# A change to a kernel

A Trainium2 kernel in Tile for eight cores. Each change is traced through the code before it is run; then its result is given, and at the end why.

## The inputs

From the reference program:

~~~python
kernel_name = 'mk_adaln_d2_jaxref_r8_e86b7f'
~~~

The reference program's inputs, by name, type and shape, before any split over the cores:

~~~text
L0_attn_x: bfloat16 [8, 1024, 128]
L0_attn_Wq: bfloat16 [512, 128]
L0_attn_Wk: bfloat16 [512, 128]
L0_attn_Wv: bfloat16 [1024, 128]
L0_ffn_w_q: bfloat16 [128, 2048]
L0_ffn_bn_gamma: bfloat16 [2048]
L0_ffn_bn_beta: bfloat16 [2048]
L0_ffn_keys: bfloat16 [8, 32, 2, 128]
L0_ffn_down_embed: bfloat16 [1024, 128]
L0_ffn_up_embed: bfloat16 [1024, 128]
L0_c: bfloat16 [8, 128]
L0_wmod: bfloat16 [128, 768]
L1_attn_W_qkva: bfloat16 [384, 128]
L1_attn_gamma: bfloat16 [128]
L1_ffn_W_r: bfloat16 [128, 128]
L1_ffn_W_k: bfloat16 [128, 128]
L1_ffn_W_v: bfloat16 [128, 128]
L1_ffn_mu_r: bfloat16 [128]
L1_ffn_mu_k: bfloat16 [128]
L1_c: bfloat16 [8, 128]
L1_wmod: bfloat16 [128, 768]
~~~

## The kernel

This version passes the check below.

~~~python
import concourse.bass as bass
import concourse.tile as tile
from concourse import mybir
from concourse.masks import make_identity
FT = mybir.ActivationFunctionType
OP = mybir.AluOpType
AX = mybir.AxisListType
ET = mybir.EngineType
f32 = mybir.dt.float32
bf16 = mybir.dt.bfloat16
f16 = mybir.dt.float16
i32 = mybir.dt.int32
PSUM = bass.MemoryType.PSUM
ALL = [list(range(8))]
LN_EXP = "natural_log_exp_and_others"
def input_shard_spec():
    core = ("core_a", "core_b", "hbm")
    return {
        "L0_attn_x": (core, None, None),
        "L0_c": (core, None),
        "L1_c": (core, None),
    }
def kernel(tc: tile.TileContext, ins: dict, outs: list) -> None:
    nc = tc.nc
    V, S, G, P = nc.vector, nc.scalar, nc.gpsimd, nc.tensor
    out = outs[0]
    with (
        tc.tile_pool(name="const", bufs=1) as cp,
        tc.tile_pool(name="work", bufs=2) as wp,
        tc.tile_pool(name="psA", bufs=2, space=PSUM) as psA,
        tc.tile_pool(name="psB", bufs=1, space=PSUM) as psB,
        tc.tile_pool(name="psC", bufs=3, space=PSUM) as psC,
    ):
        def T(shape, dt, name, tag=None):
            return cp.tile(shape, dt, name=name, tag=tag or name)
        def W(shape, dt, name, bufs=2):
            return wp.tile(shape, dt, name=name, bufs=bufs)
        def A(shape=(128, 1024), dt=f32):
            return psA.tile(list(shape), dt, name="pA")
        def B(shape=(128, 512), dt=f32):
            return psB.tile(list(shape), dt, name="pB")
        def C(shape=(128, 512), dt=f32):
            return psC.tile(list(shape), dt, name="pC")
        turn = [0]
        def BC(shape=(128, 512), dt=f32):
            turn[0] += 1
            return (B, C)[turn[0] % 2](shape, dt)
        def load(name, shape, src, eng):
            t = T(shape, bf16, name)
            eng.dma_start(out=t[:], in_=src)
            return t
        def flat(ap):
            return ap.rearrange("p a b -> p (a b)")
        def mid(ap, shape):
            return ap.unsqueeze(1).to_broadcast(shape)
        sy, sc_, gp = nc.sync, nc.scalar, nc.gpsimd
        x = load("x", [128, 8, 128], ins["L0_attn_x"][0].rearrange("(c p u) d -> p c u d", p=128, u=2), sy)
        c0 = load("c0", [128, 1], ins["L0_c"].rearrange("a k -> k a"), sc_)
        wm0 = load("wm0", [128, 768], ins["L0_wmod"][:, :], sc_)
        wq = load("wq", [128, 4, 128], ins["L0_attn_Wq"].rearrange("(g p) d -> p g d", p=128), sy)
        wk = load("wk", [128, 4, 128], ins["L0_attn_Wk"].rearrange("(g p) d -> p g d", p=128), sy)
        wv = load("wv", [128, 8, 128], ins["L0_attn_Wv"].rearrange("(g p) d -> p g d", p=128), sc_)
        S.preload_act_table_set(LN_EXP)
        ident = T([128, 128], bf16, "ident")
        make_identity(nc, ident[:])
        fq = load("fq", [128, 2048], ins["L0_ffn_w_q"][:, :], sy)
        dn = load("dn", [128, 8, 128], ins["L0_ffn_down_embed"].rearrange("(c p) d -> p c d", p=128), sy)
        keys = load("keys", [32, 8, 2, 128], ins["L0_ffn_keys"].rearrange("h k s d -> k h s d"), sy)
        gam = load("gam", [128, 16], ins["L0_ffn_bn_gamma"].rearrange("(c p) -> p c", p=128), sy)
        bet = load("bet", [128, 16], ins["L0_ffn_bn_beta"].rearrange("(c p) -> p c", p=128), sy)
        iotx = T([128, 16, 32], i32, "iotx")
        G.iota(iotx[:], pattern=[[0, 16], [1, 32]], base=0, channel_multiplier=0)
        up = T([128, 32, 128], bf16, "up")
        for k in range(4):
            gp.dma_start(out=up[k * 32:(k + 1) * 32], in_=ins["L0_ffn_up_embed"].rearrange("(i j) d -> j i d", j=32))
        c1 = load("c1", [128, 1], ins["L1_c"].rearrange("a k -> k a"), sy)
        wm1 = load("wm1", [128, 768], ins["L1_wmod"][:, :], sy)
        wa = load("wa", [128, 3, 128], ins["L1_attn_W_qkva"].rearrange("(c p) d -> p c d", p=128), sy)
        gm1 = load("gm1", [128, 1], ins["L1_attn_gamma"].rearrange("(p a) -> p a", a=1), sy)
        wst = T([128, 3, 128], bf16, "wst")
        for k, n in enumerate(("L1_ffn_W_r", "L1_ffn_W_k", "L1_ffn_W_v")):
            sy.dma_start(out=wst[:, k, :], in_=ins[n][:, :])
        mur = load("mur", [128, 1], ins["L1_ffn_mu_r"].rearrange("(p a) -> p a", a=1), sy)
        muk = load("muk", [128, 1], ins["L1_ffn_mu_k"].rearrange("(p a) -> p a", a=1), sy)
        eps = T([128, 1], f32, "eps")
        V.memset(eps[:], 1e-5)
        half20 = T([128, 1], f32, "half20")
        V.memset(half20[:], 6.931471805599453)
        one1 = T([128, 1], f32, "one1")
        V.memset(one1[:], 1.0)
        c43 = T([128, 1], f32, "c43")
        V.memset(c43[:], 43.0)
        def rsqrt(dst, v, n):
            y, a = W([128, n], f32, "rs_y"), W([128, n], f32, "rs_a")
            V.tensor_scalar(y[:].bitcast(i32), v.bitcast(i32), -0.5, float(0x5F3759DF), OP.mult, OP.add)
            for k in range(3):
                V.tensor_tensor(a[:], y[:], y[:], OP.mult)
                V.scalar_tensor_tensor(a[:], a[:], -0.5, v, OP.mult, OP.mult)
                V.scalar_tensor_tensor(dst if k == 2 else y[:], a[:], 1.5, y[:], OP.add, OP.mult)
        def ln_coef(src, t0, n):
            st, mv = W([128, n, 6], f32, "ln_st"), W([128, n, 2], f32, "ln_mv")
            rs, nb = W([128, n], f32, "ln_rs"), W([128, n], f32, "ln_nb")
            for t in range(n):
                V.bn_stats(st[:, t, :], src[:, t0 + t, :])
                V.bn_aggr(mv[:, t, :], st[:, t, :])
            S.activation(rs[:], mv[:, :, 1], FT.Ln, bias=eps[:])
            S.activation(rs[:], rs[:], FT.Exp, scale=-0.5)
            V.scalar_tensor_tensor(nb[:], mv[:, :, 0], -1.0, rs[:], OP.mult, OP.mult)
            return rs, nb
        def normalize(dst, src, t0, n, rs, nb, on_act):
            for t in range(n):
                if on_act(t):
                    S.activation(dst[:, t0 + t, :], src[:, t0 + t, :], FT.Identity, bias=nb[:, t:t + 1], scale=rs[:, t:t + 1])
                else:
                    V.tensor_scalar(dst[:, t0 + t, :], src[:, t0 + t, :], rs[:, t:t + 1], nb[:, t:t + 1], OP.mult, OP.add)
        def vcopy(d, s):
            V.tensor_copy(d, s)
        def scopy(d, s):
            S.copy(d, s)
        def mod_columns(c, wm, name, E):
            cf, sg = W([128, 1], f32, "cf"), W([128, 1], f32, "sg")
            E.tensor_copy(cf[:], c[:])
            S.activation(sg[:], cf[:], FT.Exp, scale=-1.0)
            E.tensor_scalar(sg[:], sg[:], 1.0, None, OP.add)
            V.reciprocal(sg[:], sg[:])
            rep = T([128, 128], bf16, name + "r", "mrep")
            E.tensor_tensor(sg[:], sg[:], cf[:], OP.mult)
            E.tensor_copy(rep[:], sg[:].to_broadcast([128, 128]))
            pc, mc = BC(), T([128, 6], f32, name + "c")
            for k in range(6):
                P.matmul(pc[:, k:k + 1], wm[:, k * 128:(k + 1) * 128], rep[:, 0:1], start=True, stop=True)
            (vcopy if E is V else scopy)(mc[:], pc[:, 0:6])
            E.tensor_scalar(mc[:, 1:5:3], mc[:, 1:5:3], 1.0, None, OP.add)
            clamp(E, mc[:, 2:6:3], 2)
            return rep, mc
        def clamp(E, g, n):
            lo, hi = W([128, 128], f32, "cl_lo"), W([128, 128], f32, "cl_hi")
            E.tensor_scalar(lo[:, :n], g, -0.25, None, OP.min)
            E.tensor_scalar(hi[:, :n], g, 0.25, None, OP.max)
            E.tensor_tensor(hi[:, :n], hi[:, :n], lo[:, :n], OP.subtract)
            E.tensor_scalar(g, g, 0.0, None, OP.is_ge)
            E.tensor_tensor(hi[:, :n], g, hi[:, :n], OP.mult)
            E.tensor_tensor(g, hi[:, :n], lo[:, :n], OP.add)
        def mod_rows(rep, wm, blocks, name):
            pb = BC()
            for i, k in enumerate(blocks):
                P.matmul(pb[:, i * 128:(i + 1) * 128], rep[:], wm[:, k * 128:(k + 1) * 128], start=True, stop=True)
            n = len(blocks)
            mf, mb = T([128, n, 128], f32, name + "f", "mrowf"), T([128, n, 128], bf16, name + "b")
            S.copy(flat(mf[:]), pb[:, 0:n * 128])
            for i, k in enumerate(blocks):
                if k in (1, 4):
                    G.tensor_scalar(mf[:, i, :], mf[:, i, :], 1.0, None, OP.add)
                if k in (2, 5):
                    clamp(G, mf[:, i, :], 128)
            G.tensor_copy(flat(mb[:]), flat(mf[:]))
            return mb
        def fold(mc, k, name):
            L = T([128, 128], bf16, name)
            V.tensor_scalar(L[:], ident[:], mc[:, k:k + 1], None, OP.mult)
            V.tensor_scalar(L[0:1, :], L[0:1, :], mc[0:1, k:k + 1], None, OP.subtract)
            V.tensor_copy(L[:, 0:1], mc[:, k - 1:k])
            return L
        def transpose4(pool, dst, src, t0, n, evac):
            pt = pool((128, 512), src.dtype)
            for t in range(n):
                P.transpose(pt[:, t * 128:(t + 1) * 128], src[:, t0 + t, :], ident[:])
            evac(flat(dst[:, t0:t0 + n, :]), pt[:, 0:n * 128])
        def product(dst, terms, evac):
            pa = BC()
            for o, l, m in terms:
                P.matmul(pa[:, o:o + m.shape[-1]], l, m, start=True, stop=True)
            evac(dst, pa[:])
        rep0, mc0 = mod_columns(c0, wm0, "m0", V)
        xh, h1T = T([128, 8, 128], bf16, "xh"), T([128, 8, 128], bf16, "h1T", "hs")
        wqT, wkT = T([128, 4, 128], bf16, "wqT", "rlu"), T([128, 4, 128], bf16, "wkT", "ka")
        transpose4(C, wqT, wq, 0, 4, scopy)
        transpose4(C, wkT, wk, 0, 4, scopy)
        for t0 in (0, 4):
            rs, nb = ln_coef(x, t0, 4)
            normalize(xh, x, t0, 4, rs, nb, lambda t: t % 2 == 1)
            transpose4(B, h1T, xh, t0, 4, lambda d, s: V.tensor_scalar(d, s, mc0[:, 1:2], mc0[:, 0:1], OP.mult, OP.add))
        V.memset(xh[:, :, 0:1], 1.0)
        h1f = flat(h1T[:])
        QT, KT = T([128, 4, 1024], bf16, "QT"), T([128, 4, 1024], bf16, "KT")
        def project(w, dst, g, q, evac, pool):
            pq = pool()
            P.matmul(pq[:], w[:, g, :], h1f[:, q * 512:(q + 1) * 512], start=True, stop=True)
            evac(dst[:, g, q * 512:(q + 1) * 512], pq[:])
        project(wkT, KT, 0, 0, vcopy, C)
        project(wqT, QT, 0, 0, scopy, C)
        project(wkT, KT, 0, 1, vcopy, C)
        La = fold(mc0, 1, "La")
        dga = T([128, 128], bf16, "dga")
        V.tensor_scalar(dga[:], ident[:], mc0[:, 2:3], None, OP.mult)
        tw = T([128, 8, 128], bf16, "tw", "xn")
        wvx = T([128, 8, 129], bf16, "wvx")
        V.memset(wvx[:, :, 128:129], 0.0)
        V.memset(wvx[0:1, :, 128:129], 1.0)
        def project2(w, dst, g, q):
            product(dst[:, g, q * 512:(q + 1) * 512], [(0, w[:, g, :], h1f[:, q * 512:(q + 1) * 512])], vcopy)
        def value_weights_a(h0):
            product(flat(tw[:, h0:h0 + 4, :]), [(h * 128, wv[:, h0 + h, :], dga[:]) for h in range(4)], vcopy)
        def value_weights_b(h0):
            product(wvx[:, h0:h0 + 4, 0:128], [(0, La[:], flat(tw[:, h0:h0 + 4, :]))], lambda d, p: vcopy(d, p.rearrange("p (a b) -> p a b", a=4)))
        Lt = fold(mc0, 4, "Lt")
        fx, fxT = T([128, 2048], bf16, "fx"), T([128, 16, 128], bf16, "fxT")
        dnT, dnx = T([128, 8, 128], bf16, "dnT", "o1"), T([128, 1024], bf16, "dnx")
        kT = T([128, 16, 32], bf16, "kT")
        def prep_fx(k):
            product(fx[:, k * 512:(k + 1) * 512], [(0, Lt[:], fq[:, k * 512:(k + 1) * 512])], scopy)
        def prep_fxT(k0):
            product(flat(fxT[:, k0:k0 + 4, :]), [(k * 128, fq[:, (k0 + k) * 128:(k0 + k + 1) * 128], Lt[:]) for k in range(4)], scopy)
        def prep_dnx(k):
            product(dnx[:, k * 512:(k + 1) * 512], [(0, Lt[:], flat(dnT[:])[:, k * 512:(k + 1) * 512])], scopy)
        def prep_kT(s):
            pk = BC((128, 512), bf16)
            for h in range(8):
                P.transpose(pk[:, h * 32:(h + 1) * 32], keys[:, h, s, :], ident[0:32, 0:32])
            V.tensor_copy(kT[:, s * 8:(s + 1) * 8, :], pk[:, 0:256].rearrange("p (a b) -> p a b", a=8))
        late = {}
        def prep_gb():
            late["gb"] = mod_rows(rep0, wm0, (5,), "m0")
        def prep_up(k):
            G.tensor_tensor(up[:, k * 4:(k + 1) * 4, :], up[:, k * 4:(k + 1) * 4, :], mid(late["gb"][:, 0, :], [128, 4, 128]), OP.mult)
        def prep_l1_cols():
            late["rep1"], late["mc1"] = mod_columns(c1, wm1, "m1", G)
        def prep_l1_rows():
            late["mb1"] = mod_rows(late["rep1"], wm1, (0, 1, 5), "m1")
        waT, wT = T([128, 3, 128], bf16, "waT"), T([128, 3, 128], bf16, "wT")
        wsc, wvg = T([128, 4, 128], bf16, "wsc"), T([128, 128], bf16, "wvg")
        def prep_wa():
            gs = T([128, 1], f32, "gs")
            G.tensor_scalar(gs[:], gm1[:], float(128 ** 0.5), None, OP.mult)
            transpose4(BC, waT, wa, 0, 3, lambda d, s: S.activation(d, s, FT.Copy, scale=gs[:]))
        def prep_wT():
            transpose4(BC, wT, wst, 0, 3, scopy)
            mus = T([128, 4], f32, "mus")
            G.tensor_copy(mus[:, 0:1], mur[:])
            G.tensor_copy(mus[:, 2:3], muk[:])
            G.tensor_scalar(mus[:, 1:2], mur[:], -1.0, 1.0, OP.mult, OP.add)
            G.tensor_scalar(mus[:, 3:4], muk[:], -1.0, 1.0, OP.mult, OP.add)
            for k in range(4):
                G.tensor_scalar(wsc[:, k, :], wT[:, k // 2, :], mus[:, k:k + 1], None, OP.mult)
            G.tensor_tensor(wvg[:], wT[:, 2, :], late["mb1"][:, 2, :], OP.mult)
        iot = T([128, 32, 128], f16, "iot")
        def prep_iota(k):
            G.tensor_copy(iot[:, k * 8:(k + 1) * 8, :], iotx[:, 0, k * 8:(k + 1) * 8].unsqueeze(2).to_broadcast([128, 8, 128]))
        x2 = T([128, 8, 128], f32, "x2")
        xh2, xT = T([128, 8, 128], bf16, "xh2"), T([128, 8, 128], bf16, "xT")
        def ln2(c, last):
            rs, nb = ln_coef(x2, 2 * c, 2)
            if last:
                normalize(xh2, x2, 2 * c, 2, rs, nb, lambda t: t == 1)
            else:
                for t in range(2):
                    G.tensor_scalar(xh2[:, 2 * c + t, :], x2[:, 2 * c + t, :], rs[:, t:t + 1], nb[:, t:t + 1], OP.mult, OP.add)
            (V if last else G).memset(xh2[:, 2 * c:2 * c + 2, 0:1], 1.0)
        def out_proj(ot, c, g, r):
            py = B()
            for k in range(2):
                P.matmul(py[:, k * 129:k * 129 + 129], ot[:, r, k * 128:(k + 1) * 128], wvx[:, 2 * g + r, :], start=True, stop=True)
            rl = W([128, 2], f32, "rl", 4)
            V.reciprocal(rl[:], py[:, 128:258:129])
            y, ts = W([128, 2, 128], f32, "y", 3), slice(2 * c, 2 * c + 2)
            V.tensor_tensor(y[:], py[:, 0:258].rearrange("p (a b) -> p a b", a=2)[:, :, 0:128], rl[:].unsqueeze(2).to_broadcast([128, 2, 128]), OP.mult)
            base = x if g == 0 and r == 0 else x2
            (V if c == 3 and g >= 2 else G).tensor_tensor(x2[:, ts, :], y[:], base[:, ts, :], OP.add)
        def pj(w, d, g, q):
            return lambda: project2(w, d, g, q)
        fill = {1: [pj(wkT, KT, 1, 1), lambda: value_weights_a(0)], 3: [pj(wkT, KT, 2, 0), lambda: value_weights_b(0)],
                5: [pj(wkT, KT, 2, 1), pj(wqT, QT, 3, 0)], 7: [pj(wkT, KT, 3, 0), pj(wkT, KT, 3, 1)],
                9: [lambda: value_weights_a(4), pj(wqT, QT, 0, 1)], 11: [lambda: value_weights_b(4), pj(wqT, QT, 1, 1)],
                13: [pj(wqT, QT, 2, 1), pj(wqT, QT, 3, 1)], 15: [prep_gb]}
        pool_fill = {}
        for k in range(8):
            pool_fill[16 + 4 * k] = lambda k=k: prep_up(k)
        for k in range(4):
            pool_fill[18 + 4 * k] = lambda k=k: prep_iota(k)
        units = [(c, g, j) for c in range(4) for g in range(4) for j in range(4)]
        scs = {}
        def scores(n):
            c, g, j = units[n]
            sc = A((128, 2, 2, 256))
            for k in range(2):
                for r in range(2):
                    h, o = slice(r * 64, r * 64 + 64), (2 * j + k) * 128
                    P.matmul(sc[:, r, k, :], KT[h, g, o:o + 128], QT[h, g, c * 256:(c + 1) * 256], start=True, stop=True)
            scs[n] = sc
        proj = []
        with tc.manual_schedule(engines={ET.PE}):
            project(wkT, KT, 1, 0, vcopy, C)
            project(wqT, QT, 1, 0, scopy, C)
            project(wqT, QT, 2, 0, vcopy, C)
            scores(0)
            scores(1)
            for n, (c, g, j) in enumerate(units):
                if j == 0:
                    acc = [C() for _ in range(2)]
                pe = W([128, 2, 2, 256], bf16, "gt", 3)
                ex = S.activation(pe[:].rearrange("p a b c -> p (a b c)"), scs.pop(n)[:].rearrange("p a b c -> p (a b c)"), FT.Exp)
                if n + 2 < len(units):
                    scores(n + 2)
                if j in (0, 2) and proj:
                    for f in proj.pop(0):
                        f()
                for f in fill.pop(n, ()):
                    f()
                if n in pool_fill:
                    with tc.issue_after(ex.ins):
                        pool_fill[n]()
                for k in range(2):
                    for h in range(2):
                        hs_ = slice(h * 64, h * 64 + 64)
                        P.matmul(acc[h][:].rearrange("p (a b) -> p a b", a=2), xh[hs_, 2 * j + k, :], pe[hs_, :, k, :],
                                 start=j == 0 and k == 0, stop=j == 3 and k == 1)
                if j == 3:
                    ot = W([128, 2, 256], bf16, "ot", 3)
                    o0 = W([128, 512], f32, "two")
                    V.tensor_copy(o0[:], acc[0][:])
                    V.tensor_tensor(flat(ot[:]), o0[:], acc[1][:], OP.add)
                    if n == 3:
                        proj.append([])
                    proj += [[lambda ot=ot, c=c, g=g, r=r: out_proj(ot, c, g, r)] for r in range(2)]
                    if g == 3 and c < 3:
                        proj[-1].append(lambda c=c: ln2(c, False))
                    if g == 1 and c > 1:
                        proj[-2].append(lambda c=c: transpose4(C, xT, xh2, 2 * c - 4, 2, vcopy))
            for p in proj:
                for f in p:
                    f()
            ln2(3, True)
            for k in range(4):
                prep_fx(k)
            for k in range(4):
                prep_fxT(4 * k)
            pC = C()
            for t in range(8):
                P.matmul(pC[:, 0:128], xh2[:, t, :], xh2[:, t, :], start=t == 0, stop=t == 7)
            Cs = T([128, 128], bf16, "Cs")
            V.tensor_scalar(Cs[:], pC[:, 0:128], 1.0 / 8192, None, OP.mult)
            transpose4(C, xT, xh2, 4, 4, scopy)
            mine = T([128, 32], f32, "mine")
            for k0 in (0, 8):
                pg = A()
                for k in range(8):
                    P.matmul(pg[:, k * 128:(k + 1) * 128], fx[:, (k0 + k) * 128:(k0 + k + 1) * 128], Cs[:], start=True, stop=True)
                for k in range(8):
                    j = W([128, 128], bf16, "junk")
                    V.scalar_tensor_tensor(j[:], pg[:, k * 128:(k + 1) * 128], 1.0, fxT[:, k0 + k, :], OP.mult, OP.mult,
                                           accum_out=mine[:, 16 + k0 + k:17 + k0 + k])
                V.tensor_copy(mine[:, k0:k0 + 8], pg[:].rearrange("p (a b) -> p a b", a=8)[:, :, 0])
            for t in (0, 4):
                transpose4(BC, dnT, dn, t, 4, scopy)
            for k in range(2):
                prep_kT(k)
            for k in range(2):
                prep_dnx(k)
        every = T([128, 8, 32], f32, "every")
        with tc.collective(replica_groups=ALL, shared_outs=[every[:]], sems=1) as cc:
            (recv,) = cc.sems
            inc = cc.remote_dma_broadcast_einops(every[:], mine[:], remote_sem=recv, repeat="R p f -> S p R f")
            cc.wait_inc(recv, inc, acquire=[every[:]])
        xq = xT[:].rearrange("p t (q s) -> p q t s", q=4)
        ga = T([128, 8, 32, 32], bf16, "ga")
        def gelu(i0):
            pa = A()
            for i in range(4):
                for q in range(4):
                    P.matmul(pa[q * 32:(q + 1) * 32, i * 256:(i + 1) * 256], dnx[:, (i0 + i) * 32:(i0 + i + 1) * 32], xq[:, q],
                             start=True, stop=True, tile_position=(0, q * 32))
            return S.activation(ga[:, :, i0:i0 + 4, :].rearrange("p t i s -> p i t s"), pa[:].rearrange("p (i t s) -> p i t s", i=4, t=8), FT.Gelu_apprx_tanh)
        tot = T([128, 32], f32, "tot")
        V.tensor_reduce(tot[:], every[:].rearrange("p r f -> p f r"), AX.X, OP.add)
        var = T([128, 16], f32, "var")
        V.tensor_tensor(var[:], tot[:, 0:16], tot[:, 0:16], OP.mult)
        V.tensor_tensor(var[:], tot[:, 16:32], var[:], OP.subtract)
        V.tensor_scalar(var[:], var[:], 0.0, None, OP.max)
        sc16, bi16 = T([128, 16], f32, "sc16"), T([128, 16], f32, "bi16")
        V.tensor_scalar(var[:], var[:], 1e-5, None, OP.add)
        rsqrt(sc16[:], var[:], 16)
        V.tensor_tensor(sc16[:], sc16[:], gam[:], OP.mult)
        k2 = T([128, 16, 32], bf16, "k2")
        V.tensor_tensor(k2[:], kT[:], sc16[:].unsqueeze(2).to_broadcast([128, 16, 32]), OP.mult)
        V.tensor_tensor(bi16[:], tot[:, 0:16], sc16[:], OP.mult)
        zb = T([128, 16, 128], bf16, "zb")
        G.memset(zb[:], 0.0)
        V.tensor_tensor(zb[:, :, 0], bet[:], bi16[:], OP.subtract)
        pwe = C()
        for k in range(16):
            P.matmul(pwe[:, k * 32:(k + 1) * 32], fxT[:, k, :], k2[:, k, :], start=True, stop=False)
            P.matmul(pwe[:, k * 32:(k + 1) * 32], zb[:, k, :], kT[:, k, :], start=False, stop=True)
        we = T([128, 512], bf16, "we")
        V.tensor_copy(we[:], pwe[:])
        for k in range(8):
            last = gelu(4 * k)
        sims = {}
        def sim(t):
            sims[t] = C()
            P.matmul(sims[t][:], xT[:, t, :], we[:], start=True, stop=True)
            if t >= 2:
                e = T([128, 512], f32, "sim%d" % t, {2: "x", 3: "xn", 4: "wvx", 5: "wv", 6: "dn"}.get(t))
                S.copy(e[:], sims[t][:])
                sims[t] = e
        for t in range(8):
            sim(t)
        x3 = T([128, 8, 128], f32, "x3")
        identh = T([128, 128], f16, "identh")
        V.tensor_copy(identh[:], ident[:])
        sel, RO = {}, {}
        def select(c):
            X8, Y8 = W([128, 16, 8], f32, "X8"), W([128, 16, 8], f32, "Y8")
            for u in range(2):
                psim = sims.pop(2 * c + u)
                sx = W([128, 16, 32], i32, "sx")
                V.scalar_tensor_tensor(sx[:], psim[:].bitcast(i32).rearrange("p (a b) -> p a b", a=16), -32, iotx[:], OP.bitwise_and, OP.bitwise_or)
                for h in range(8):
                    V.max(X8[:, u * 8 + h, :], sx[:, h, :].bitcast(f32))
                for h in range(8):
                    V.max(Y8[:, u * 8 + h, :], sx[:, 8 + h, :].bitcast(f32))
            xi, yi = W([128, 16, 8], i32, "xi"), W([128, 16, 8], i32, "yi")
            V.tensor_scalar(xi[:], X8[:].bitcast(i32), 31, 5, OP.bitwise_and, OP.logical_shift_left)
            V.tensor_scalar(yi[:], Y8[:].bitcast(i32), 31, None, OP.bitwise_and)
            cand, cidx = W([128, 16, 20], f32, "cand"), W([128, 16, 20], i32, "cidx")
            for E, o, a, b, op in ((V, cand, X8, Y8, OP.add), (G, cidx, xi, yi, OP.add)):
                E.tensor_tensor(o[:, :, 0:8], a[:, :, 0:1].to_broadcast([128, 16, 8]), b[:], op)
                E.tensor_tensor(o[:, :, 8:12], a[:, :, 1:2].to_broadcast([128, 16, 4]), b[:, :, 0:4], op)
                E.tensor_tensor(o[:, :, 12:16].rearrange("p h (a b) -> p h a b", a=2), a[:, :, 2:4].unsqueeze(3).to_broadcast([128, 16, 2, 2]),
                                b[:, :, 0:2].unsqueeze(2).to_broadcast([128, 16, 2, 2]), op)
                E.tensor_tensor(o[:, :, 16:20], a[:, :, 4:8], b[:, :, 0:1].to_broadcast([128, 16, 4]), op)
            V.scalar_tensor_tensor(cand[:].bitcast(i32), cand[:].bitcast(i32), -1024, cidx[:], OP.bitwise_and, OP.bitwise_or)
            best = W([128, 16, 8], f32, "best")
            for h in range(16):
                V.max(best[:, h, :], cand[:, h, :])
            d8, z = W([128, 16, 8], f32, "d8"), W([128, 16], f32, "z")
            V.tensor_tensor(d8[:], best[:], best[:, :, 0:1].to_broadcast([128, 16, 8]), OP.subtract)
            if c == 0:
                with tc.issue_after(last.ins):
                    pre = S.preload_act_table_set(LN_EXP)
                with tc.issue_after(pre.ins):
                    S.activation(d8[:], d8[:], FT.Exp)
            else:
                S.activation(d8[:], d8[:], FT.Exp)
            V.tensor_reduce(z[:], d8[:], AX.X, OP.add)
            V.reciprocal(z[:], z[:])
            pack = W([128, 3, 128], f16, "pack")
            V.tensor_tensor(pack[:, 0, :].rearrange("p (h k) -> p h k", k=8), d8[:], z[:].unsqueeze(2).to_broadcast([128, 16, 8]), OP.mult)
            ib = W([128, 2, 128], i32, "ib")
            bi = flat(best[:]).bitcast(i32)
            V.tensor_scalar(ib[:, 0, :], bi, 5, 31, OP.logical_shift_right, OP.bitwise_and)
            V.tensor_scalar(ib[:, 1, :], bi, 31, None, OP.bitwise_and)
            G.tensor_copy(pack[:, 1:3, :], ib[:])
            ppk = C((128, 512), f16)
            for k in range(3):
                P.transpose(ppk[:, k * 128:(k + 1) * 128], pack[:, k, :], identh[:])
            pkT = W([128, 3, 128], f16, "pkT")
            S.copy(flat(pkT[:]), ppk[:, 0:384])
            sel[c] = pkT
        def build(c):
            pkT = sel.pop(c)
            O = T([128, 32, 128], f16, "O%d" % c, ("QT", "KT")[c % 2])
            sh = [128, 32, 128]
            V.tensor_tensor(O[:], iot[:], mid(pkT[:, 1, :], sh), OP.is_equal)
            R2 = W([128, 32, 128], f16, "R2", 2)
            for k in range(0, 32, 8):
                R = W([128, 8, 128], f16, "R")
                V.tensor_tensor(R[:], iot[:, k:k + 8, :], mid(pkT[:, 2, :], [128, 8, 128]), OP.is_equal)
                V.tensor_tensor(R2[:, k:k + 8, :], R[:], mid(pkT[:, 0, :], [128, 8, 128]), OP.mult)
            RO[c] = (R2, O)
        def tokens(c):
            R, O = RO.pop(c)
            pgs = [A((128, 32, 32)) for _ in range(2)]
            for s_ in range(32):
                for q in range(4):
                    for u in range(2):
                        tk = q * 32 + s_
                        P.matmul(pgs[u][q * 32:(q + 1) * 32, s_, :], R[u * 64:(u + 1) * 64, :, tk], O[u * 64:(u + 1) * 64, :, tk],
                                 start=True, stop=True, tile_position=(u * 64, q * 32))
            return pgs
        def mix(c, pgs):
            py = B()
            for u in range(2):
                t = 2 * c + u
                gt, m = W([128, 32, 32], bf16, "gt", 3), W([128, 32, 32], bf16, "m")
                S.copy(gt[:], pgs[u][:].rearrange("p s i -> p i s"))
                V.tensor_tensor(m[:], gt[:], ga[:, t], OP.mult)
                for i in range(32):
                    for q in range(4):
                        P.matmul(py[q * 32:(q + 1) * 32, u * 128:(u + 1) * 128], m[q * 32:(q + 1) * 32, i, :], up[q * 32:(q + 1) * 32, i, :],
                                 start=i == 0, stop=i == 31, tile_position=(q * 32, q * 32))
            V.tensor_tensor(flat(x3[:, 2 * c:2 * c + 2, :]), py[:, 0:256], flat(x2[:, 2 * c:2 * c + 2, :]), OP.add)
        x4 = T([128, 8, 128], f32, "x4", "fq")
        xh4, xnT = T([128, 8, 128], bf16, "xh4", "xh2b"), T([128, 4, 128, 2], bf16, "xnT")
        ys, o1 = T([128, 4, 256], f32, "ys", "fx"), T([128, 4, 128, 2], bf16, "o1")
        hs = T([128, 1025], bf16, "hs")
        V.memset(hs[:, 0:1], 0.0)
        ob = T([128, 8, 128], bf16, "ob", "xh")
        def sigmoid(dst, src, n):
            e = W([128, n], f32, "sg_e")
            S.activation(e[:], src, FT.Relu, bias=c43[:])
            S.activation(e[:], e[:], FT.Exp, scale=-1.0, bias=c43[:])
            S.activation(e[:], e[:], FT.Ln, bias=one1[:])
            S.activation(dst, e[:], FT.Exp, scale=-1.0)
        def layer1(c):
            t0 = 2 * c
            rs, nb = ln_coef(x3, t0, 2)
            xh3, h3 = W([128, 2, 128], f16, "xh3"), W([128, 2, 128], f16, "h3")
            for t in range(2):
                S.activation(xh3[:, t, :], x3[:, t0 + t, :], FT.Identity, bias=nb[:, t:t + 1], scale=rs[:, t:t + 1])
            V.tensor_tensor(h3[:], xh3[:], mid(mb1[:, 1, :], [128, 2, 128]), OP.mult)
            V.tensor_tensor(h3[:], h3[:], mid(mb1[:, 0, :], [128, 2, 128]), OP.add)
            nn, sq = W([128, 2], f32, "nn"), W([128, 2, 128], f16, "sq")
            for t in range(2):
                S.activation(sq[:, t, :], h3[:, t, :], FT.Square, accum_out=nn[:, t:t + 1])
            V.tensor_scalar(nn[:], nn[:], 1e-24, None, OP.max)
            S.activation(nn[:], nn[:], FT.Ln, scale=2.0 ** 20)
            S.activation(nn[:], nn[:], FT.Exp, scale=-0.5, bias=half20[:])
            xn = W([128, 2, 128], bf16, "xnb")
            for t in range(2):
                V.tensor_scalar(xn[:, t, :], h3[:, t, :], nn[:, t:t + 1], None, OP.mult)
            pt = C((128, 512), bf16)
            for t in range(2):
                P.transpose(pt[:, t * 128:(t + 1) * 128], xn[:, t, :], ident[:])
            S.copy(xnT[:, c].rearrange("p a u -> p u a"), pt[:, 0:256].rearrange("p (u a) -> p u a", u=2))
            xc = flat(xnT[:, c])
            pa, pq = C(), C()
            P.matmul(pa[:, 0:256], waT[:, 2, :], xc, start=True, stop=True)
            P.matmul(pa[:, 256:512], waT[:, 1, :], xc, start=True, stop=True)
            P.matmul(pq[:, 0:256], waT[:, 0, :], xc, start=True, stop=True)
            sa = W([128, 256], f32, "sa")
            sigmoid(sa[:], pa[:, 0:256], 256)
            V.tensor_tensor_scan(ys[:, c, :], sa[:], pa[:, 256:512], 0.0 if c == 0 else ys[:, c - 1, 255:256], OP.mult, OP.add)
            V.scalar_tensor_tensor(flat(o1[:, c]), pq[:, 0:256], mc1[:, 2:3], ys[:, c, :], OP.mult, OP.mult)
            pt = C((128, 512), bf16)
            for t in range(2):
                P.transpose(pt[:, t * 128:(t + 1) * 128], o1[:, c, :, t], ident[:])
            V.tensor_tensor(flat(x4[:, t0:t0 + 2, :]), pt[:, 0:256], flat(x3[:, t0:t0 + 2, :]), OP.add)
            rs, nb = ln_coef(x4, t0, 2)
            for t in range(2):
                S.activation(xh4[:, t0 + t, :], x4[:, t0 + t, :], FT.Identity, bias=nb[:, t:t + 1], scale=rs[:, t:t + 1])
            pt = C((128, 512), bf16)
            for t in range(2):
                P.transpose(pt[:, t * 128:(t + 1) * 128], xh4[:, t0 + t, :], ident[:])
            o = 1 + c * 256
            S.activation(hs[:, o:o + 256].rearrange("p (a u) -> p u a", u=2), pt[:, 0:256].rearrange("p (u a) -> p u a", u=2), FT.Identity,
                         bias=mc1[:, 3:4], scale=mc1[:, 4:5])
            now, prev = hs[:, o:o + 256], hs[:, o - 1:o + 255]
            pk, prv = C(), C()
            P.matmul(pk[:, 0:256], wsc[:, 2, :], now, start=True, stop=False)
            P.matmul(pk[:, 0:256], wsc[:, 3, :], prev, start=False, stop=True)
            rl, ka = W([128, 256], bf16, "relu"), W([128, 128, 2], bf16, "ka2")
            S.activation(rl[:], pk[:, 0:256], FT.Relu)
            V.tensor_tensor(flat(ka[:]), rl[:], rl[:], OP.mult)
            for t in range(2):
                P.matmul(prv[:, t * 128:(t + 1) * 128], now.rearrange("p (a u) -> p a u", u=2)[:, :, t], wsc[:, 0, :], start=True, stop=False)
                P.matmul(prv[:, t * 128:(t + 1) * 128], prev.rearrange("p (a u) -> p a u", u=2)[:, :, t], wsc[:, 1, :], start=False, stop=True)
                P.matmul(prv[:, 256 + t * 128:384 + t * 128], ka[:, :, t], wvg[:], start=True, stop=True)
            sr = W([128, 256], f32, "sr")
            sigmoid(sr[:], prv[:, 0:256], 256)
            V.tensor_tensor(sr[:], prv[:, 256:512], sr[:], OP.mult)
            oc = flat(ob[:, t0:t0 + 2, :])
            V.tensor_tensor(oc, sr[:], flat(x4[:, t0:t0 + 2, :]), OP.add)
            allo = T([128, 8, 256], bf16, "allo%d" % c, ("fxT", "zb", "keys", "allo3")[c])
            with tc.collective(replica_groups=ALL, shared_outs=[allo[:]], sems=1) as cc:
                (rcv,) = cc.sems
                inc = cc.remote_dma_broadcast_einops(allo[:], oc, remote_sem=rcv, repeat="R p f -> S p R f")
                cc.wait_inc(rcv, inc, acquire=[allo[:]])
            dst = out.rearrange("r (c p u) d -> c p r (u d)", p=128, u=2)[c]
            sy.dma_start(out=dst[:, 0:4], in_=allo[:, 0:4, :])
            sc_.dma_start(out=dst[:, 4:8], in_=allo[:, 4:8, :])
        pg = {}
        select(0)
        build(0)
        pg[0] = tokens(0)
        prep_l1_cols()
        prep_l1_rows()
        prep_wa()
        prep_wT()
        mc1, mb1 = late["mc1"], late["mb1"]
        select(1)
        build(1)
        mix(0, pg.pop(0))
        pg[1] = tokens(1)
        select(2)
        build(2)
        mix(1, pg.pop(1))
        pg[2] = tokens(2)
        select(3)
        build(3)
        layer1(0)
        mix(2, pg.pop(2))
        layer1(1)
        pg[3] = tokens(3)
        mix(3, pg.pop(3))
        layer1(2)
        layer1(3)
~~~

## The check

Each version is built for the chip and then run in the instruction-level simulator with its race detector on. The run must end, and the outputs must be finite and agree with the reference within bounds. A version can fail by a data race, a semaphore race, a deadlock, NaN or inf, wrong values, a read of memory that it has not written, or a refusal by the build. The simulator fills memory that was never written with NaN and refuses most reads of bytes that still belong to an earlier tile. Tile gives a tile its slot at its first write; tiles of one tag take their slots in the order in which the code first writes them, while other ready work may be reordered; a deadlock over slots is found when the kernel is built.

## Change 1, to the kernel above

~~~diff
--- before.py
+++ after.py
@@ -84,12 +84,8 @@
         muk = load("muk", [128, 1], ins["L1_ffn_mu_k"].rearrange("(p a) -> p a", a=1), sy)
         eps = T([128, 1], f32, "eps")
         V.memset(eps[:], 1e-5)
-        half20 = T([128, 1], f32, "half20")
-        V.memset(half20[:], 6.931471805599453)
-        one1 = T([128, 1], f32, "one1")
-        V.memset(one1[:], 1.0)
-        c43 = T([128, 1], f32, "c43")
-        V.memset(c43[:], 43.0)
+        mhalf = T([128, 2], f32, "mhalf")
+        V.memset(mhalf[:], -0.5)
         def rsqrt(dst, v, n):
             y, a = W([128, n], f32, "rs_y"), W([128, n], f32, "rs_a")
             V.tensor_scalar(y[:].bitcast(i32), v.bitcast(i32), -0.5, float(0x5F3759DF), OP.mult, OP.add)
@@ -97,16 +93,25 @@
                 V.tensor_tensor(a[:], y[:], y[:], OP.mult)
                 V.scalar_tensor_tensor(a[:], a[:], -0.5, v, OP.mult, OP.mult)
                 V.scalar_tensor_tensor(dst if k == 2 else y[:], a[:], 1.5, y[:], OP.add, OP.mult)
-        def ln_coef(src, t0, n):
+        def ln_coef(src, t0, n, on_act=True):
             st, mv = W([128, n, 6], f32, "ln_st"), W([128, n, 2], f32, "ln_mv")
             rs, nb = W([128, n], f32, "ln_rs"), W([128, n], f32, "ln_nb")
             for t in range(n):
                 V.bn_stats(st[:, t, :], src[:, t0 + t, :])
                 V.bn_aggr(mv[:, t, :], st[:, t, :])
-            S.activation(rs[:], mv[:, :, 1], FT.Ln, bias=eps[:])
-            S.activation(rs[:], rs[:], FT.Exp, scale=-0.5)
+            if not on_act:
+                G.tensor_scalar(rs[:], mv[:, :, 1], 1e-5, None, OP.add)
+                G.tensor_tensor(rs[:], rs[:], mhalf[:, 0:n], OP.pow)
+            else:
+                S.activation(rs[:], mv[:, :, 1], FT.Ln, bias=eps[:])
+                S.activation(rs[:], rs[:], FT.Exp, scale=-0.5)
             V.scalar_tensor_tensor(nb[:], mv[:, :, 0], -1.0, rs[:], OP.mult, OP.mult)
             return rs, nb
+        def scale_shift(d, s, rs, nb, on_v):
+            if on_v:
+                V.tensor_scalar(d, s, rs, nb, OP.mult, OP.add)
+            else:
+                S.activation(d, s, FT.Identity, bias=nb, scale=rs)
         def normalize(dst, src, t0, n, rs, nb, on_act):
             for t in range(n):
                 if on_act(t):
@@ -243,13 +248,14 @@
             for k in range(4):
                 G.tensor_scalar(wsc[:, k, :], wT[:, k // 2, :], mus[:, k:k + 1], None, OP.mult)
             G.tensor_tensor(wvg[:], wT[:, 2, :], late["mb1"][:, 2, :], OP.mult)
+            G.tensor_scalar(wvg[:], wvg[:], 0.5, None, OP.mult)
         iot = T([128, 32, 128], f16, "iot")
         def prep_iota(k):
             G.tensor_copy(iot[:, k * 8:(k + 1) * 8, :], iotx[:, 0, k * 8:(k + 1) * 8].unsqueeze(2).to_broadcast([128, 8, 128]))
         x2 = T([128, 8, 128], f32, "x2")
         xh2, xT = T([128, 8, 128], bf16, "xh2"), T([128, 8, 128], bf16, "xT")
         def ln2(c, last):
-            rs, nb = ln_coef(x2, 2 * c, 2)
+            rs, nb = ln_coef(x2, 2 * c, 2, last)
             if last:
                 normalize(xh2, x2, 2 * c, 2, rs, nb, lambda t: t == 1)
             else:
@@ -257,15 +263,19 @@
                     G.tensor_scalar(xh2[:, 2 * c + t, :], x2[:, 2 * c + t, :], rs[:, t:t + 1], nb[:, t:t + 1], OP.mult, OP.add)
             (V if last else G).memset(xh2[:, 2 * c:2 * c + 2, 0:1], 1.0)
         def out_proj(ot, c, g, r):
-            py = B()
+            py = (C if c == 3 and g == 3 and r == 0 else B)()
             for k in range(2):
                 P.matmul(py[:, k * 129:k * 129 + 129], ot[:, r, k * 128:(k + 1) * 128], wvx[:, 2 * g + r, :], start=True, stop=True)
             rl = W([128, 2], f32, "rl", 4)
             V.reciprocal(rl[:], py[:, 128:258:129])
+            if c == 3 and g >= 2:
+                for k in range(2):
+                    V.scalar_tensor_tensor(x2[:, 2 * c + k, :], py[:, k * 129:k * 129 + 128], rl[:, k:k + 1], x2[:, 2 * c + k, :], OP.mult, OP.add)
+                return
             y, ts = W([128, 2, 128], f32, "y", 3), slice(2 * c, 2 * c + 2)
             V.tensor_tensor(y[:], py[:, 0:258].rearrange("p (a b) -> p a b", a=2)[:, :, 0:128], rl[:].unsqueeze(2).to_broadcast([128, 2, 128]), OP.mult)
             base = x if g == 0 and r == 0 else x2
-            (V if c == 3 and g >= 2 else G).tensor_tensor(x2[:, ts, :], y[:], base[:, ts, :], OP.add)
+            G.tensor_tensor(x2[:, ts, :], y[:], base[:, ts, :], OP.add)
         def pj(w, d, g, q):
             return lambda: project2(w, d, g, q)
         fill = {1: [pj(wkT, KT, 1, 1), lambda: value_weights_a(0)], 3: [pj(wkT, KT, 2, 0), lambda: value_weights_b(0)],
@@ -389,11 +399,14 @@
         pwe = C()
         for k in range(16):
             P.matmul(pwe[:, k * 32:(k + 1) * 32], fxT[:, k, :], k2[:, k, :], start=True, stop=False)
-            P.matmul(pwe[:, k * 32:(k + 1) * 32], zb[:, k, :], kT[:, k, :], start=False, stop=True)
+            pw = P.matmul(pwe[:, k * 32:(k + 1) * 32], zb[:, k, :], kT[:, k, :], start=False, stop=True)
         we = T([128, 512], bf16, "we")
         V.tensor_copy(we[:], pwe[:])
-        for k in range(8):
-            last = gelu(4 * k)
+        for k in range(3):
+            gelu(4 * k)
+        with tc.issue_after(pw.ins):
+            for k in range(3, 8):
+                last = gelu(4 * k)
         sims = {}
         def sim(t):
             sims[t] = C()
@@ -436,7 +449,7 @@
             V.tensor_tensor(d8[:], best[:], best[:, :, 0:1].to_broadcast([128, 16, 8]), OP.subtract)
             if c == 0:
                 with tc.issue_after(last.ins):
-                    pre = S.preload_act_table_set(LN_EXP)
+                    pre = S.preload_act_table_set("exp_and_others")
                 with tc.issue_after(pre.ins):
                     S.activation(d8[:], d8[:], FT.Exp)
             else:
@@ -495,26 +508,22 @@
         hs = T([128, 1025], bf16, "hs")
         V.memset(hs[:, 0:1], 0.0)
         ob = T([128, 8, 128], bf16, "ob", "xh")
-        def sigmoid(dst, src, n):
-            e = W([128, n], f32, "sg_e")
-            S.activation(e[:], src, FT.Relu, bias=c43[:])
-            S.activation(e[:], e[:], FT.Exp, scale=-1.0, bias=c43[:])
-            S.activation(e[:], e[:], FT.Ln, bias=one1[:])
-            S.activation(dst, e[:], FT.Exp, scale=-1.0)
         def layer1(c):
-            t0 = 2 * c
-            rs, nb = ln_coef(x3, t0, 2)
+            t0, fast = 2 * c, c == 3
+            rs, nb = ln_coef(x3, t0, 2, False)
             xh3, h3 = W([128, 2, 128], f16, "xh3"), W([128, 2, 128], f16, "h3")
             for t in range(2):
-                S.activation(xh3[:, t, :], x3[:, t0 + t, :], FT.Identity, bias=nb[:, t:t + 1], scale=rs[:, t:t + 1])
+                scale_shift(xh3[:, t, :], x3[:, t0 + t, :], rs[:, t:t + 1], nb[:, t:t + 1], fast and t == 0)
             V.tensor_tensor(h3[:], xh3[:], mid(mb1[:, 1, :], [128, 2, 128]), OP.mult)
             V.tensor_tensor(h3[:], h3[:], mid(mb1[:, 0, :], [128, 2, 128]), OP.add)
             nn, sq = W([128, 2], f32, "nn"), W([128, 2, 128], f16, "sq")
             for t in range(2):
-                S.activation(sq[:, t, :], h3[:, t, :], FT.Square, accum_out=nn[:, t:t + 1])
+                if fast:
+                    V.scalar_tensor_tensor(sq[:, t, :], h3[:, t, :], 1.0, h3[:, t, :], OP.mult, OP.mult, accum_out=nn[:, t:t + 1])
+                else:
+                    S.activation(sq[:, t, :], h3[:, t, :], FT.Square, accum_out=nn[:, t:t + 1])
             V.tensor_scalar(nn[:], nn[:], 1e-24, None, OP.max)
-            S.activation(nn[:], nn[:], FT.Ln, scale=2.0 ** 20)
-            S.activation(nn[:], nn[:], FT.Exp, scale=-0.5, bias=half20[:])
+            G.tensor_tensor(nn[:], nn[:], mhalf[:], OP.pow)
             xn = W([128, 2, 128], bf16, "xnb")
             for t in range(2):
                 V.tensor_scalar(xn[:, t, :], h3[:, t, :], nn[:, t:t + 1], None, OP.mult)
@@ -528,16 +537,17 @@
             P.matmul(pa[:, 256:512], waT[:, 1, :], xc, start=True, stop=True)
             P.matmul(pq[:, 0:256], waT[:, 0, :], xc, start=True, stop=True)
             sa = W([128, 256], f32, "sa")
-            sigmoid(sa[:], pa[:, 0:256], 256)
+            S.activation(sa[:], pa[:, 0:256], FT.Tanh, scale=0.5)
+            V.tensor_scalar(sa[:], sa[:], 0.5, 0.5, OP.mult, OP.add)
             V.tensor_tensor_scan(ys[:, c, :], sa[:], pa[:, 256:512], 0.0 if c == 0 else ys[:, c - 1, 255:256], OP.mult, OP.add)
             V.scalar_tensor_tensor(flat(o1[:, c]), pq[:, 0:256], mc1[:, 2:3], ys[:, c, :], OP.mult, OP.mult)
             pt = C((128, 512), bf16)
             for t in range(2):
                 P.transpose(pt[:, t * 128:(t + 1) * 128], o1[:, c, :, t], ident[:])
             V.tensor_tensor(flat(x4[:, t0:t0 + 2, :]), pt[:, 0:256], flat(x3[:, t0:t0 + 2, :]), OP.add)
-            rs, nb = ln_coef(x4, t0, 2)
-            for t in range(2):
-                S.activation(xh4[:, t0 + t, :], x4[:, t0 + t, :], FT.Identity, bias=nb[:, t:t + 1], scale=rs[:, t:t + 1])
+            rs, nb = ln_coef(x4, t0, 2, False)
+            for t in range(2):
+                scale_shift(xh4[:, t0 + t, :], x4[:, t0 + t, :], rs[:, t:t + 1], nb[:, t:t + 1], fast and t == 0)
             pt = C((128, 512), bf16)
             for t in range(2):
                 P.transpose(pt[:, t * 128:(t + 1) * 128], xh4[:, t0 + t, :], ident[:])
@@ -552,12 +562,14 @@
             S.activation(rl[:], pk[:, 0:256], FT.Relu)
             V.tensor_tensor(flat(ka[:]), rl[:], rl[:], OP.mult)
             for t in range(2):
-                P.matmul(prv[:, t * 128:(t + 1) * 128], now.rearrange("p (a u) -> p a u", u=2)[:, :, t], wsc[:, 0, :], start=True, stop=False)
-                P.matmul(prv[:, t * 128:(t + 1) * 128], prev.rearrange("p (a u) -> p a u", u=2)[:, :, t], wsc[:, 1, :], start=False, stop=True)
-                P.matmul(prv[:, 256 + t * 128:384 + t * 128], ka[:, :, t], wvg[:], start=True, stop=True)
+                r = pk[:, 256 + t * 128:384 + t * 128]
+                P.matmul(r, now.rearrange("p (a u) -> p a u", u=2)[:, :, t], wsc[:, 0, :], start=True, stop=False)
+                P.matmul(r, prev.rearrange("p (a u) -> p a u", u=2)[:, :, t], wsc[:, 1, :], start=False, stop=True)
+            for t in range(2):
+                P.matmul(prv[:, t * 128:(t + 1) * 128], ka[:, :, t], wvg[:], start=True, stop=True)
             sr = W([128, 256], f32, "sr")
-            sigmoid(sr[:], prv[:, 0:256], 256)
-            V.tensor_tensor(sr[:], prv[:, 256:512], sr[:], OP.mult)
+            S.activation(sr[:], pk[:, 256:512], FT.Tanh, scale=0.5)
+            V.scalar_tensor_tensor(sr[:], sr[:], 1.0, prv[:, 0:256], OP.add, OP.mult)
             oc = flat(ob[:, t0:t0 + 2, :])
             V.tensor_tensor(oc, sr[:], flat(x4[:, t0:t0 + 2, :]), OP.add)
             allo = T([128, 8, 256], bf16, "allo%d" % c, ("fxT", "zb", "keys", "allo3")[c])
@@ -579,18 +591,11 @@
         mc1, mb1 = late["mc1"], late["mb1"]
         select(1)
         build(1)
-        mix(0, pg.pop(0))
-        pg[1] = tokens(1)
-        select(2)
-        build(2)
-        mix(1, pg.pop(1))
-        pg[2] = tokens(2)
-        select(3)
-        build(3)
-        layer1(0)
-        mix(2, pg.pop(2))
-        layer1(1)
-        pg[3] = tokens(3)
-        mix(3, pg.pop(3))
-        layer1(2)
-        layer1(3)
+        for c in range(4):
+            mix(c, pg.pop(c))
+            if c < 3:
+                pg[c + 1] = tokens(c + 1)
+            layer1(c)
+            if c < 2:
+                select(c + 2)
+                build(c + 2)
~~~

### Trace

1. Hunks in order.
 - Constants: `half20`, `one1`, `c43` go; `mhalf` [128,2] f32 arrives.
 - `ln_coef` gains a GpSimd branch (add 1e-5, then `OP.pow`); `scale_shift` is new.
 - `prep_wT`: `wvg` is scaled by 0.5 in place.
 - `ln2`: passes `last` on as `on_act`.
 - `out_proj`: one PSUM tile moves from psB to psC; a fused tail serves c=3, g>=2.
 - Gelu: groups 3..7 go under `issue_after(pw.ins)`.
 - `select(0)`: preloads `"exp_and_others"`.
 - `layer1`: tanh instead of the Relu/Exp/Ln sigmoid, pow norms, the `r` product moves from `prv` to `pk[:, 256:512]`, and a `fast` path serves c=3.
 - Tail: one loop of mix, tokens, layer1, select, build.

2. Names. Is a removed tile still read? `half20` served only the old norm Exp; `one1` and `c43` only `sigmoid`, whose two calls are both replaced. `eps` stays, for the ScalarE branch. `mhalf` is written by `V.memset(mhalf[:], -0.5)` before any trace of `ln_coef`. The tags `half20`, `one1`, `c43` and `sg_e` disappear, so space shrinks.

3. `ln_coef` shapes. The first two calls use n=4 with the default `on_act=True`, so `mhalf[:, 0:4]` is never formed. Every False call has n=2: `ln2(0..2)` and two in each `layer1`. `mv[:, :, 1]` is [128,2] with stride 2, and `mhalf[:, 0:2]` agrees.
 All operands lie in SBUF, so the GpSimd bar on PSUM is not touched. The two G instructions work on equal partitions, and each Q7 core owns its 16; `nb` on VectorE reads `rs` under a tracked dependency. Is pow legal as a GpSimd `tensor_tensor` operation? The Trainium skill does not say, and no printed line uses it earlier. This remains a build risk.

4. Pow values. Variance is nonnegative, so var + 1e-5 to the power -0.5 is finite, at most about 316. In the norm, `V.tensor_scalar(nn[:], nn[:], 1e-24, None, OP.max)` comes first, so the result is at most 1e12. The old form gave exp(-0.5·ln(nn·2^20) + 10·ln 2) = nn^-0.5, the same quantity.

5. `out_proj`, c=3, g=2 and 3. The old path scaled both 128-column blocks by `rl`, then added. New, k=0 takes columns 0:128 and k=1 takes 129:257, each with `rl[:, k:k+1]`, which holds the reciprocals of columns 128 and 257. The blocks match. `x2` at tiles 6 and 7 was written for g=0, r=0 from `x` on G, so the in-place read finds data. One input is PSUM, one SBUF, and the scalar is [128,1]: only one PSUM tensor, as VectorE requires.

6. Can the C slot block the manual PE order? n=3 pushes an empty list and two projections; pops come at j=0 and j=2. n=4 pops the empty one, n=6 pops r0, n=8 pops r1. In steady state three lists remain after n=63: (g2,r1), (g3,r0), (g3,r1). The middle one takes C. By then the two `acc` tiles of g=3 are complete on PE, and `o0` and the `ot` add release them without any later PE work. Third-slot users before it, the `xT` transposes included, are evacuated by `vcopy`. Banks: psA 2×2, psB 1, psC 3, eight in all, unchanged. No cycle.

7. Gelu ordering. `pw` ends as the k=15 second matmul. Does it depend on a gelu group? Its operands are `zb`, `kT`, `fxT`, `k2`, and its tile is `pwe` in psC; gelu uses psA, `dnx`, `xq`. The edge runs one way. Groups 0..2 are free: 0 and 1 take the two psA slots, 2 waits for group 0's activation. Groups 3..7 follow. `last` is the activation of k=7, so `last.ins` exists. `ga` columns i0 = 0..28 are all still written.

8. Activation tables. Does the new set contain Tanh? The ScalarE page lists tanh in `exp_and_others`, with the cheap functions as filler. No Ln remains after `select`: both `layer1` calls of `ln_coef` pass False. An Exp from `prep_l1_cols` scheduled elsewhere gets a load put before it by the back end, per the same page. Correctness does not hang on the preload.

9. Sigmoid algebra. `sa` = 0.5·tanh(0.5x) + 0.5 = sigmoid(x), in place on f32. For `sr`: (tanh(0.5r)+1)·prv, where prv carries half of W_v·gate, since `G.tensor_scalar(wvg[:], wvg[:], 0.5, None, OP.mult)` halves it once. Halving bf16 is exact. The product is sigmoid(r)·value. The final `scalar_tensor_tensor` has `sr` in SBUF and one PSUM operand.

10. `pk` sharing one bank. The key group on columns 0:256 opens and closes first. Relu reads those columns. Then the t=0 `r` group starts on 256:384, clearing the bank's written bits. Is any group open then? The key group has had its second matmul with `start=False, stop=True`, and bits, not data, are cleared. t=0 finishes before t=1 starts on 384:512, which clears bits again after t=0's sum is done.
 The collision question: ScalarE reading 0:256 while PE writes 256:384 is same bank, same quadrants. Tile serialises two engines on one bank of one tensor, so the `r` matmuls wait for Relu. `prv` is written in 0:256 and read only there.

11. `fast` path. For c=3 `accum_out=nn[:, t:t+1]` is f32, a form also used with `mine`. `scale_shift` on VectorE has two f32 [128,1] scalars, one dtype. t=1 goes to ScalarE; both write separate rows of `xh3`, `xh4`.

12. New tail. Trips: c=0 does mix(0), tokens(1), layer1(0), select(2), build(2); c=1 does mix(1), tokens(2), layer1(1), select(3), build(3); c=2 mix(2), tokens(3), layer1(2); c=3 mix(3), layer1(3).
 tokens(2) needs `RO[2]`, made at c=0; tokens(3) needs `RO[3]`, made at c=1. psA: tokens(c+1) takes both slots after mix(c) has traced its reads. O2 reuses tag `QT` after tokens(0); O3 reuses `KT` after tokens(1) at c=0. R2 has two slots: R2 of chunk 2 replaces chunk 0's. select(2) reads sims 4 and 5, already in SBUF.

13. `layer1` chain and collectives. `hs` column c·256 comes from layer1(c-1), or the memset for c=0; `ys[:, c-1]` likewise. `x3` rows come from mix(c), traced just before. allo0 reuses `fxT`, allo1 `zb`, allo2 `keys`; the last readers, the `pwe` matmuls and `prep_kT`, are traced earlier. Each collective needs only that core's `oc` and its peers' in the same order, so the new interleaving makes no cross-core cycle.

14. Weighing. No ordering, slot or value fault was found. The riskiest new access is the `r` product sharing a bank with `pk[:, 0:256]`, closed by the completed key group and by Tile's same-bank serialisation against `S.activation(rl[:], pk[:, 0:256], FT.Relu)`. What stays open is legality of pow on GpSimd, a refusal if anything. The forecast is a pass.

Verdict before the run: it passes the check (chance of passing: 83 in 100).

### Result

The version passed the check.

## Why change 1 passed

A near version produced NaN or inf:

~~~text
concourse.bass_interp.WorkerFailure: Worker process crashed during simulation: 1 (exit code 1), 3 (exit code 1), 4 (exit code 1), 5 (exit code 1), 6 (exit code 1), 7 (exit code 1), 8 (exit code 1)
Worker 1 raised bass_rust.NonfiniteError: dt.float32@pC_4825_set+256:[[512, 128], [1, 256]]_acted has 16 nonfinite elements, 0.048828125%
(The other workers' errors are in this exception's `raised`, and on stderr.)
~~~

From that version to this one (the hunks that bear on the fault; 6 others are left out):

~~~diff
--- before.py
+++ after.py
@@ -516,18 +509,7 @@
         V.memset(hs[:, 0:1], 0.0)
         ob = T([128, 8, 128], bf16, "ob", "xh")
-        def sigmoid(dst, src, n, fast):
-            e = W([128, n], f32, "sg_e")
-            if fast:
-                S.activation(e[:], src, FT.Exp, scale=-1.0)
-                V.tensor_scalar(e[:], e[:], 1e30, 1.0, OP.min, OP.add)
-                V.reciprocal(dst, e[:])
-                return
-            S.activation(e[:], src, FT.Relu, bias=c43[:])
-            S.activation(e[:], e[:], FT.Exp, scale=-1.0, bias=c43[:])
-            S.activation(e[:], e[:], FT.Ln, bias=one1[:])
-            S.activation(dst, e[:], FT.Exp, scale=-1.0)
         def layer1(c):
             t0, fast = 2 * c, c == 3
-            rs, nb = ln_coef(x3, t0, 2)
+            rs, nb = ln_coef(x3, t0, 2, False)
             xh3, h3 = W([128, 2, 128], f16, "xh3"), W([128, 2, 128], f16, "h3")
             for t in range(2):
@@ -557,5 +538,6 @@
             P.matmul(pq[:, 0:256], waT[:, 0, :], xc, start=True, stop=True)
             sa = W([128, 256], f32, "sa")
-            sigmoid(sa[:], pa[:, 0:256], 256, fast)
+            S.activation(sa[:], pa[:, 0:256], FT.Tanh, scale=0.5)
+            V.tensor_scalar(sa[:], sa[:], 0.5, 0.5, OP.mult, OP.add)
             V.tensor_tensor_scan(ys[:, c, :], sa[:], pa[:, 256:512], 0.0 if c == 0 else ys[:, c - 1, 255:256], OP.mult, OP.add)
             V.scalar_tensor_tensor(flat(o1[:, c]), pq[:, 0:256], mc1[:, 2:3], ys[:, c, :], OP.mult, OP.mult)
@@ -587,6 +569,6 @@
                 P.matmul(prv[:, t * 128:(t + 1) * 128], ka[:, :, t], wvg[:], start=True, stop=True)
             sr = W([128, 256], f32, "sr")
-            sigmoid(sr[:], pk[:, 256:512], 256, fast)
-            V.tensor_tensor(sr[:], prv[:, 0:256], sr[:], OP.mult)
+            S.activation(sr[:], pk[:, 256:512], FT.Tanh, scale=0.5)
+            V.scalar_tensor_tensor(sr[:], sr[:], 1.0, prv[:, 0:256], OP.add, OP.mult)
             oc = flat(ob[:, t0:t0 + 2, :])
             V.tensor_tensor(oc, sr[:], flat(x4[:, t0:t0 + 2, :]), OP.add)
~~~

The easiest place to break is the gate `pk[:, 256:512]`, where a sigmoid is formed from an unbounded product. This version writes `S.activation(sr[:], pk[:, 256:512], FT.Tanh, scale=0.5)`: tanh stays within -1 to 1, and `(tanh + 1)` times `prv`, with `wvg` already halved, is the sigmoid times the value. `sa` uses the same identity.

The near version called `sigmoid(sr[:], pk[:, 256:512], 256, fast)`, whose fast branch begins `S.activation(e[:], src, FT.Exp, scale=-1.0)`. For an input below about -88.7 that exponential exceeds float32. The clamp to 1e30 sits in the next instruction, so it acts on an infinity already produced.

The message fits: a float32 `pC` tile at `+256:[[512, 128], [1, 256]]`, suffix `_acted`, is 128 rows of 256 columns, and 16 of 32768 is the printed 0.048828125%. It names no instruction, but this call is the only activation shown that reads just columns 256:512 of a `pC` tile. Of the two instructions that `sigmoid` can begin with, only the fast `Exp` can turn a finite product into a nonfinite value, so the chunk is 3, since `fast` is `c == 3`.

The kernel before the change was protected by `FT.Relu` with `bias=c43[:]`, which holds the exponent at 43 or less. The deciding rule comes from the message: a nonfinite activation result is an error even if a later line would clamp it. Because the clamp would leave 1e30, the final value on a chip might be sound; not run.

The trace in hindsight. The forecast was right. Step 9 decided it, by the algebra of tanh and the single halving of `wvg`, but it never asked about the range of the gate input, which is what broke the near version; step 4 asked that only of the pow inputs. Step 14 named the bank shared inside `pk` as the riskiest access, and the near version's failure lay in the values of that same region instead. The result settles step 3's open doubt: the build accepts `OP.pow` on GpSimd. That the chip computes it alike is not run. No step rested on left-out lines.

To carry over. When a change rewrites a sigmoid, trace the largest intermediate the activation can yield, instruction by instruction: a clamp placed after an `Exp` does not keep that `Exp` finite.
